# A change to a kernel

A Trainium2 kernel in raw Bass. Each change is traced through the code before it is run; then its result is given, and at the end why.

## The inputs

From the reference program:

~~~python
kernel_name = 'mk_xattn_ffn_d1_seqx_r4_190d19'
~~~

The reference program's inputs, by name, type and shape:

~~~text
x: float32 [16, 256, 256]
ctx_1024: float32 [16, 256, 256]
L0_xattn_Wq: float32 [256, 16, 64]
L0_xattn_bq: float32 [16, 64]
L0_xattn_Wk: float32 [256, 16, 64]
L0_xattn_bk: float32 [16, 64]
L0_xattn_Wv: float32 [256, 16, 64]
L0_xattn_bv: float32 [16, 64]
L0_xattn_Wo: float32 [16, 64, 256]
L0_xattn_bo: float32 [256]
L0_ffn_wq: float32 [256, 256]
L0_ffn_bq: float32 [256]
L0_ffn_wk: float32 [256, 256]
L0_ffn_bk: float32 [256]
L0_ffn_wv: float32 [256, 256]
L0_ffn_bv: float32 [256]
L0_ffn_wo: float32 [256, 256]
L0_ffn_bo: float32 [256]
L0_ffn_ln1_g: float32 [256]
L0_ffn_ln1_b: float32 [256]
L0_ffn_ln2_g: float32 [256]
L0_ffn_ln2_b: float32 [256]
L0_ffn_wr: float32 [256, 8]
L0_ffn_w1: float32 [8, 256, 1024]
L0_ffn_b1: float32 [8, 1024]
L0_ffn_w2: float32 [8, 1024, 256]
L0_ffn_b2: float32 [8, 256]
~~~

## The kernel

This version passes the check below. Parts that the changes do not touch are left out, as marked.

~~~python
from contextlib import ExitStack
import concourse.bass as bass
from concourse import mybir
F32 = mybir.dt.float32
F32R = mybir.dt.float32r
BF16 = mybir.dt.bfloat16
I32 = mybir.dt.int32
U32 = mybir.dt.uint32
ALU = mybir.AluOpType
ACT = mybir.ActivationFunctionType
AX_X = mybir.AxisListType.X
P = 128
# ... lines 13 to 15 left out
def xattn_moe(nc, x, ctx, Wq, bq, Wk, bk, Wv, bv, Wo, bo, swq, sbq, swk, sbk, swv, sbv, swo, sbo,
              g1, b1n, g2, b2n, wr, w1, b1, w2, b2, out):
    B, S, D = x.shape
    _, H, HD = Wq.shape
    E, _, F = w1.shape
    T = B * S
    C = -(-T // 4)
    KD, TT = D // P, S // P
    HT = H * HD // P
    SD = D // H
    GX, GY = H // 2, H // 4
# ... lines 27 to 29 left out
    assert S == 256 and D == 256 and HD == 64 and SD == 16 and H == 16 and E == 8 and C == 1024
    SPARE = 256
    n2_d = nc.dram_tensor("n2_rows", (T, D), F32).ap()
    gates_d = nc.dram_tensor("gate_rows", (T * 2, 1), F32).ap()
    route_d = nc.dram_tensor("route_rows", (B, P, TT * 16), F32).ap()
    qk_d = [nc.dram_tensor(f"self_{n}_rows", (H, 3, SD, S), F32).ap() for n in "qk"]
    slot_d = [nc.dram_tensor(f"slot_tokens_{j}", (E * C, 1), I32).ap() for j in range(2)]
    whole = ExitStack()
    with whole:
        def sem(name):
            return whole.enter_context(nc.semaphore(name))
# ... lines 41 to 46 left out
        Op = [psum(f"attn_out{k}") for k in range(2)]
        Dn = [psum(f"dense{k}") for k in range(2)]
# ... lines 49 to 53 left out
        g2c, b2c = keep("g2c", [P, KD]), keep("b2c", [P, KD])
        part_a = ExitStack()
        def sa(name, shape, dt=F32):
            return part_a.enter_context(nc.sbuf_tensor(name, shape, dt))
# ... lines 58 to 64 stand in the diff
        QT, KT = sa("QT", [P, HT, S]), sa("KT", [P, HT, S])
        Vx = sa("Vx", [P, TT, H, HD])
# ... lines 67 to 73 stand in the diff
        SQ, SK = sa("self_q", [P, HT, S], F32R), sa("self_k", [P, HT, S], F32R)
        Vs = sa("Vs", [P, TT, H, 2 * SD])
# ... lines 76 to 84 stand in the diff
        bqc, bkc = sa("bqc", [P, HT]), sa("bkc", [P, HT])
        columns = sa("columns", [P, 4, KD])
        sbqc, sbkc, g1c, b1c = (columns[:, k, :] for k in range(4))
        wrs = sa("wrs", [P, KD, E])
        nm = sa("neg_max", [P, TT, H])
        nmy = sa("self_neg_max", [P, TT, H])
        bvc, sbvc = nmy[:, 0, 0:HT], nmy[:, 0, HT:HT + KD]
        my = sa("shift_rows", [P, S])
        spare_ids, no_ids = (OY[:, k, 0:E * C // P].bitcast(I32) for k in range(2))
        by_tile = sa("by_tile", [P, 4, TT])
        neghalf, tok_f, rs_zn, rs_xn = (by_tile[:, k, :] for k in range(4))
        den, rcx, rcy = sa("den", [P, 2, 4]), sa("rcx", [P, 2, 4]), sa("rcy", [P, TT * 4])
        st = sa("ln_st", [P, TT, 6])
        zs, xs = ((st, sa(f"mv_{n}", [P, TT, 2]), rs) for n, rs in (("z_n1", rs_zn), ("x_n2", rs_xn)))
        stats = {"z": zs, "n1": zs, "x": xs, "n2": xs}
        R = sa("route", [P, TT, 16])
        mr = sa("masked_ranks", [P, TT, 2, E])
        eq, m1 = mr[:, 0, :, :], mr[:, 1, :, :]
        L2 = sa("L2", [P, TT, E])
        M = sa("masks", [P, TT, 2, E], BF16)
        slot, oob = L2[:, :, 0:2], L2[:, :, 2:4]
        slot_u = sa("slot_u", [P, TT, 2], U32)
        tok_i = sa("tok_i", [P, TT], I32)
# ... lines 108 to 111 left out
        w1s, w2s = sc("w1s", [P, KD, F]), sc("w2s", [P, FT, D])
        W1 = [(sc(f"W1h{k}", [P, KD, F], F32R), sc(f"W1l{k}", [P, KD, F], F32R)) for k in range(2)]
        W2 = [(sc(f"W2h{k}", [P, FT, D], F32R), sc(f"W2l{k}", [P, FT, D], F32R)) for k in range(2)]
        b1e = [sc(f"b1e{k}", [P, FT]) for k in range(2)]
        b2e = [sc(f"b2e{k}", [P, D]) for k in range(2)]
        Xg = [sc(f"Xg{k}", [P, 2, D]) for k in range(4)]
        XTf = sc("XTf", [P, KD, 256])
        XT = [(sc(f"XTh{k}", [P, KD, 256], F32R), sc(f"XTl{k}", [P, KD, 256], F32R)) for k in range(2)]
        hid = [sc(f"hid{k}", [P, 2, 256]) for k in range(2)]
        HT_ = [(sc(f"Hh{k}", [P, FT, 256], F32R), sc(f"Hl{k}", [P, FT, 256], F32R)) for k in range(2)]
        ys = [sc(f"ys{k}", [P, 2, D]) for k in range(2)]
# ... lines 123 to 139 left out
        ld_qkb, ld_small, ld_x, ld_c, ld_r = sem("ld_qkb"), sem("ld_small"), sem("ld_x"), sem("ld_c"), sem("ld_r")
# ... lines 141 to 146 left out
        mv_done = {n: sem(f"mv_{n}") for n in ("x", "z", "n1", "n2")}
        rs_done = {n: sem(f"rs_{n}") for n in ("x", "z", "n1", "n2")}
        rs_link = {n: sem(f"rs_link_{n}") for n in ("x", "z", "n1", "n2")}
        bn_link = {n: sem(f"bn_link_{n}") for n in ("x", "z", "n1", "n2")}
        ln_done = {n: sem(f"ln_{n}") for n in ("x", "z", "n1", "n2")}
        dense_full, dense_hi, dense_free = ([sem(f"dense{k}_{n}") for k in range(2)] for n in ("full", "hi", "free"))
        scoresT_full, scoresT_free = ([sem(f"scoresT{k}_{n}") for k in range(2)] for n in ("full", "exp"))
        scores_full, scores_free = ([sem(f"scores{k}_{n}") for k in range(2)] for n in ("full", "free"))
        negy_full, moved = sem("negy_full"), sem("moved")
        x_max_done, p_norm = sem("x_max_done"), sem("p_norm")
# ... lines 157 to 163 stand in the diff
        qk_stored = [[sem(f"stored_{n}{t}") for t in range(KD)] for n in "qk"]
        qk_placed = [[sem(f"placed_{n}{c}") for c in range(4)] for n in "qk"]
        shift_placed = sem("shift_placed")
        ld_self = sem("ld_self")
# ... lines 168 to 170 left out
        def split(src, w):
            return [(src, w[0], w[1])]
        def wide(buf):
            return buf.rearrange("p (k n) -> p k n", k=KD)
# ... lines 175 to 190 left out
        def first(b, n=1):
            return isinstance(b, int) and b < n
# ... lines 193 to 213 left out
        def has(b):
            return not isinstance(b, int) or 0 <= b < B
# ... lines 216 to 229 left out
        DENSE = [("P3bT", -3), ("v01", 0), ("v11", 0), ("logits", -3), ("T0", 1), ("T1", 1), ("q0", 1), ("P2T", -1),
# ... lines 231 to 234 left out
        dbank = {job: n % 2 for n, (job, _) in enumerate(DENSE)}
# ... lines 236 to 245 left out
        def dense(job):
            return Dn[dbank[job]]
        def is_full(job, i):
            return dense_full[dbank[job]], D_USE[dbank[job]].upto(job, i)
        def has_hi(job, i):
            return dense_hi[dbank[job]], D_HI[dbank[job]].upto(job, i)
        def is_free(job, i):
            return dense_free[dbank[job]], D_USE[dbank[job]].upto(job, i)
# ... lines 254 to 258 left out
        def wait_dense(pe, job, i):
            wait_before(pe, dense_free[dbank[job]], D_USE[dbank[job]].upto(job, i))
# ... lines 261 to 263 left out
        def bank(ps, n=2):
            return ps[:, :].rearrange("p (a c) -> p a c", a=n)
        ROWS = (slice(0, 64), slice(64, 128))
        def three(pe, outp, lhs, rhs, a, b, start, stop):
            pe.matmul(outp, a(lhs[0]), b(rhs[0]), start=start, stop=False)
            pe.matmul(outp, a(lhs[1]), b(rhs[0]), start=False, stop=False)
            return pe.matmul(outp, a(lhs[0]), b(rhs[1]), start=False, stop=stop)
        def project_3(pe, job, lhs, rhs):
            for j in range(2):
                for k in range(KD):
                    last = three(pe, bank(dense(job))[:, j, :], lhs, rhs, lambda m: m[:, k, j * P:(j + 1) * P],
                                 lambda m: m[:, k, :], k == 0, k == KD - 1)
            last.then_inc(dense_full[dbank[job]], 1)
        def project_f32(pe, job, lhs, rhs):
            for j in range(2):
                for k in range(KD):
                    last = pe.matmul(bank(dense(job))[:, j, :], lhs[:, k, j * P:(j + 1) * P], rhs[:, k, :],
                                     start=k == 0, stop=k == KD - 1)
            last.then_inc(dense_full[dbank[job]], 1)
        def pe_transpose_in(pe, src, dst):
            for t in range(TT):
                for k in range(KD):
                    last = pe.transpose(bank(dst)[:, k, t * P:(t + 1) * P], src[:, t, k * P:(k + 1) * P], ident[:, :])
            return last
        def pe_project(pe, job, w, act_t, t0):
            for j in range(2):
                for k in range(KD):
                    last = three(pe, bank(dense(job))[:, j, :], w, act_t,
                                 lambda m, k=k, j=j: m[:, k, (t0 + j) * P:(t0 + j + 1) * P],
                                 lambda m, k=k: m[:, k, :], k == 0, k == KD - 1)
            last.then_inc(dense_full[dbank[job]], 1)
        def pe_T(pe, i, n):
            b, job = i + 1, f"T{n}"
            if not has(b):
                return
            wait_dense(pe, job, i)
            if n == 0:
# ... lines 301 to 307 stand in the diff
                return
            wait_dense(pe, job, i)
            if n == 0:
                pe.wait_ge(*is_free("T0" if kind == "q" else "T1", i))
                if first(b):
                    pe.wait_ge(w_lo, 1 if kind == "q" else 2)
            pe_project(pe, job, *((Wqs, zT) if kind == "q" else (Wks, cT)), 2 * n)
        def pe_v(pe, i, n, half):
# ... lines 316 to 319 left out
            if first(b):
                pe.wait_ge(w_lo, 3)
            for k in range(KD):
                last = three(pe, dense(job)[:, :], cT, Wvs, lambda m: m[:, k, n * P:(n + 1) * P],
                             lambda m: m[:, k, half * 512:(half + 1) * 512], k == 0, k == KD - 1)
            last.then_inc(dense_full[dbank[job]], 1)
        def x1_batch(i, t):
            return i + 1 if t < 2 else i
        def pe_X1(pe, i, t):
# ... lines 329 to 336 left out
            for q in range(TT):
                at = slice(q * P, (q + 1) * P)
                for s, rows in enumerate(ROWS):
                    last = pe.matmul(bank(Sn[s])[:, q, :], QT[rows, t, at], KT[rows, t, :], start=True, stop=True)
# ... lines 341 to 344 left out
        def pe_Y1(pe, i, t):
# ... lines 346 to 353 left out
            for q in range(TT):
                for s in range(2):
                    rows = slice(64 * s, 64 * s + 3 * SD)
                    last = pe.matmul(bank(Sn[s])[:, q, :], SQ[rows, t, q * P:(q + 1) * P], SK[rows, t, :],
# ... lines 358 to 369 left out
        def pe_XT(pe, i, p):
            if not has(i):
                return
            pe.wait_ge(p_norm, i * GX + p + 1)
# ... lines 374 to 381 left out
        def pe_Y2(pe, i, u):
# ... lines 383 to 390 left out
            for j in range(2):
                for s in range(2):
                    rows = slice(64 * s, 64 * s + 3 * SD + 1)
                    last = pe.matmul(bank(Sp[s])[:, j, :], SK[rows, 2 * g + j, k * P:(k + 1) * P],
# ... lines 395 to 397 left out
        def pe_XAV(pe, i, p):
# ... lines 399 to 404 left out
            if p == GX // 2:
                for job in ("v01", "v11"):
                    pe.wait_ge(*is_free(job, i))
            wait_some(pe, ot_ready, b * GX + p)
            for s in range(2):
                pe.wait_ge(scoresT_free[s], ST_USE.upto(f"X{p}", i))
            for k in range(TT):
                for s, rows in enumerate(ROWS):
                    last = pe.matmul(Op[0][rows, 0:S], Vx[:, k, 2 * p + s, :], PT[:, s, k * S:(k + 1) * S],
# ... lines 414 to 416 left out
        def pe_YAV(pe, i, u):
# ... lines 418 to 427 left out
            for j in range(4):
                pe.matmul(Op[1][32 * j:32 * j + 32, 0:S], Vs[:, k, 4 * g + j, :],
                          PT[:, 2 + 2 * (u % 2) + j % 2, j // 2 * S:(j // 2 + 1) * S], start=k == 0, stop=k == TT - 1)\
                    .then_inc(y2_av, 1)
        def pe_YT(pe, i, g):
# ... lines 433 to 437 left out
            for q in range(TT):
                last = pe.transpose(dense(job)[:, q * P:(q + 1) * P], OY[:, g % 2, q * P:(q + 1) * P], ident[:, :])
            last.then_inc(dense_full[dbank[job]], 1)
        def pe_XO(pe, i, q, half):
            if not has(i):
                return
            if q == 0 and half == 0:
# ... lines 445 to 456 stand in the diff
            if not has(i - 1):
# ... lines 458 to 464 stand in the diff
            wait_dense(pe, job, i)
            if job == "P2q":
                pe.wait_ge(norm_halves, i)
                if first(i - 1):
# ... lines 469 to 473 left out
        def pe_P3aT(pe, i):
# ... lines 475 to 478 left out
            pe_transpose_in(pe, O2, dense("P3aT")).then_inc(dense_full[dbank["P3aT"]], 1)
        def pe_P3am(pe, i):
# ... lines 481 to 484 left out
            project_f32(pe, "P3am", O2T, swos)
        def pe_P3bT(pe, i):
# ... lines 487 to 489 left out
            pe.wait_ge(ln_done["n2"], i - 2)
            pe_transpose_in(pe, n2, dense("P3bT")).then_inc(dense_full[dbank["P3bT"]], 1)
        def pe_logits(pe, i):
# ... lines 493 to 496 left out
            for t in range(TT):
                for k in range(KD):
                    last = pe.matmul(dense("logits")[:, t * E:(t + 1) * E], tf[:, k, t * P:(t + 1) * P], wrs[:, k, :],
                                     start=k == 0, stop=k == KD - 1)
            last.then_inc(dense_full[dbank["logits"]], 1)
        def pe_ranks(pe, i):
# ... lines 503 to 509 left out
            o = dense("ranks")
# ... lines 511 to 513 left out
            pe.matmul(o[:, 16:32], ones_b[:, :], mm[0], start=False, stop=False)
            last = pe.matmul(o[:, 16:32], ones_b[:, :], macc[:, :], start=False, stop=True)
            last.then_inc(dense_full[dbank["ranks"]], 1)
        def pe_biases(pe):
# ... lines 518 to 524 stand in the diff
                                 start=t == 0, stop=t == KD - 1)
            last.then_inc(bias_full, 1)
        cnt_full, idsT_full = sem("cnt_full"), sem("idsT_full")
# ... lines 528 to 546 left out
        TB, MB, YB = Sp[0], [Sp[1], Sn[0], Sn[1], Op[0]], [Op[1], Dn[0]]
# ... lines 548 to 552 left out
        def c_T(pe, j, k):
# ... lines 554 to 556 left out
            if not (first(j) and k == 0):
                pe.wait_ge(xtf_ready, g)
            for q in range(2):
                for d in range(KD):
                    last = pe.transpose(bank(TB)[:, d, q * P:(q + 1) * P], Xg[r][:, q, d * P:(d + 1) * P], ident[:, :])
            last.then_inc(cx_full, 1)
        def c_M1(pe, j, k):
# ... lines 564 to 567 left out
            for c in range(4):
                if not (first(j) and k == 0):
                    pe.wait_ge(relu_done, g * 4 + c - 3)
                for i2 in range(2):
                    f = 2 * c + i2
                    for d in range(KD):
                        last = three(pe, bank(MB[c])[:, i2, :], W1[e2], XT[k % 2], lambda m: m[:, d, f * P:(f + 1) * P],
                                     lambda m: m[:, d, :], d == 0, d == KD - 1)
# ... lines 576 to 706 left out
        def _(act):
            def split_hi(tensors):
                for n in tensors:
                    act.wait_ge(ld_w[n], 16)
                    for src, h, _ in weight_parts[n][1]:
                        last = act.activation(h, src, ACT.Copy, scale=XS if n == 0 else 1.0)
                    last.then_inc(w_hi, 1)
            def T(i, n):
# ... lines 715 to 717 left out
                act.wait_ge(*is_full(job, i))
                act.activation((zT, cT)[n][0], bank(dense(job)), ACT.Copy).then_inc(dense_hi[dbank[job]], 1)
            def q(i, n):
# ... lines 721 to 723 left out
                act.wait_ge(*is_full(job, i))
                for j in range(2):
                    last = act.activation(QT[:, 2 * n + j, :], bank(dense(job))[:, j, :], ACT.Identity,
                                          bias=bqc[:, 2 * n + j:2 * n + j + 1])
                last.then_inc(dense_free[dbank[job]], 1)
            def v(i, n, half):
# ... lines 730 to 732 left out
                act.wait_ge(*is_full(job, i))
                act.activation(Vx[:, n, half * 8:half * 8 + 8, :],
                               dense(job)[:, :].rearrange("p (h c) -> p h c", c=HD), ACT.Copy)\
                   .then_inc(dense_free[dbank[job]], 1)
            def neg_y(i, half):
# ... lines 738 to 741 left out
                act.activation(my[0:H // 2, :].bitcast(F32R), Sn[0][0:H // 2, 0:S], ACT.Copy).then_inc(scores_free[0], 1)
            def x_exp(i, t):
# ... lines 744 to 747 left out
                for s in range(2):
# ... lines 749 to 754 left out
                    for q in range(TT):
                        last = act.activation(PN[:, r, s, q, :], bank(Sn[s])[:, q, :], ACT.Exp, bias=nm[:, q, h:h + 1],
                                              accum_out=den[:, r, 2 * s + q:2 * s + q + 1])
                    last.then_inc(scores_free[s], 1)
            def xt_out(i, p):
# ... lines 760 to 762 left out
                wait_some(act, x2_av, (i * GX + p) * 2)
                act.activation(PT[:, 0, :], Sp[0][:, :], ACT.Copy).then_inc(scoresT_free[0], 1)
            def ot(i, p):
# ... lines 766 to 772 stand in the diff
                    return
                for s in range(2):
                    act.wait_ge(scoresT_full[s], ST_USE.upto(f"Y{u}", i))
                    wait_some(act, y2_av, b * 32 + 4 * (u - 1))
                    act.activation(PT[:, 2 + 2 * (u % 2) + s, :], Sp[s][:, :], ACT.Exp, scale=YS).then_inc(scoresT_free[s], 1)
            def affine(job, g, c):
                for k in range(KD):
                    last = act.activation(tf[:, k, :], bank(dense(job))[:, k, :], ACT.Identity, scale=g[:, k:k + 1],
                                          bias=c[:, k:k + 1])
                return last
            def P3bT(i):
                if not has(i - 3):
                    return
                act.wait_ge(*is_full("P3bT", i))
                affine("P3bT", g2c, b2c).then_inc(dense_free[dbank["P3bT"]], 1)
            def P2T(i):
                if not has(i - 1):
                    return
                act.wait_ge(*is_full("P2T", i))
                affine("P2T", g1c, b1c).then_inc(dense_free[dbank["P2T"]], 1)
            def P2(i, job):
                if not has(i - 1):
                    return
                act.wait_ge(*is_full(job, i))
                if job == "P2v":
                    act.activation(Vs[:, :, :, 0:SD], dense(job)[:, :].rearrange("p (t h r) -> p t h r", t=TT, r=SD),
                                   ACT.Copy).then_inc(dense_free[dbank[job]], 1)
                    return
                parts, bias = (q_parts, sbqc) if job == "P2q" else (k_parts, sbkc)
                if has(i - 2):
                    for t in range(KD):
                        act.wait_ge(qk_stored[job == "P2k"][t], (i - 1) * 48)
                for j in range(2):
                    last = act.activation(parts[0][:, j, :], bank(dense(job))[:, j, :], ACT.Identity,
                                          bias=bias[:, j:j + 1])
                last.then_inc(dense_hi[dbank[job]], 1)
            def P3aT(i):
                if not has(i - 2):
                    return
                act.wait_ge(*is_full("P3aT", i))
                act.activation(O2T[:, :, :], bank(dense("P3aT")), ACT.Copy).then_inc(dense_free[dbank["P3aT"]], 1)
# ... lines 814 to 827 left out
            def body(i):
# ... lines 829 to 878 left out
                if first(i):
                    act.wait_ge(ld_self, 80)
# ... lines 881 to 884 left out
            def weights(e, e2):
# ... lines 886 to 888 left out
                act.activation(W1[e2][0][:, :, :], w1s[:, :, :], ACT.Copy).then_inc(we_hi, 1)
# ... lines 890 to 892 left out
                act.activation(W2[e2][0][:, :, :], w2s[:, :, :], ACT.Copy).then_inc(we_hi, 1)
# ... lines 894 to 902 left out
            def relu(j, k):
# ... lines 904 to 906 left out
                for c in range(5):
# ... lines 908 to 915 left out
                    if c:
                        act.wait_ge(relu_done, g * 4 + c)
                        if c == 1 and not (first(j) and k < 2):
                            act.wait_ge(m2_full, g - 1)
                        act.activation(HT_[k % 2][0][:, 2 * c - 2:2 * c, :], hid[(c - 1) % 2][:, :, :],
                                       ACT.Copy).then_inc(h_hi, 1)
# ... lines 922 to 937 left out
        def _(dve):
            def f32(ap):
                return ap.bitcast(F32)
            def split_lo(tensors):
                for n in tensors:
                    dve.wait_ge(w_hi, n + 1)
                    for src, h, low in weight_parts[n][1]:
                        if n == 0:
                            last = dve.scalar_tensor_tensor(low, src, XS, f32(h), ALU.mult, ALU.subtract)
                        else:
                            last = dve.tensor_tensor(low, src, f32(h), ALU.subtract)
                    last.then_inc(w_lo, 1)
            def ln_stats(n, src, b):
                st, mv, _ = stats[n]
                for t in range(TT):
                    last = dve.bn_stats(st[:, t, :], src[:, t, :])
# ... lines 954 to 958 left out
            def ln_apply(n, src, dst, b):
                _, mv, rs = stats[n]
                dve.wait_ge(rs_done[n], b + 1)
                for t in range(TT):
                    last = dve.tensor_scalar(dst[:, t, :], src[:, t, :], mv[:, t, 0:1], rs[:, t:t + 1],
                                             ALU.subtract, ALU.mult)
                last.then_inc(ln_done[n], 1)
            def lnx_stats(b):
                if not has(b):
                    return
                dve.wait_ge(ld_x, b * 16 + 16)
# ... lines 970 to 976 stand in the diff
                dve.wait_ge(*is_free("XOm", b))
                ln_stats("z", xb, b)
            def lnz_apply(b):
# ... lines 980 to 982 left out
                ln_apply("z", xb, z, b)
            def ln1_stats(b):
                if not has(b):
                    return
                dve.wait_ge(ln_done["z"], b + 1)
# ... lines 988 to 994 stand in the diff
                dve.wait_ge(*is_free("P3am", b + 2))
                ln_stats("n2", zk, b)
            def ln2_apply(b):
# ... lines 998 to 1000 left out
                ln_apply("n2", zk, n2, b)
            def T_lo(i, n):
# ... lines 1003 to 1007 left out
                dve.tensor_tensor(m[1], bank(dense(job)), f32(m[0]), ALU.subtract)\
                   .then_inc(dense_free[dbank[job]], 1)
            def k(i, n):
# ... lines 1011 to 1013 left out
                dve.wait_ge(*is_full(job, i))
                for t in (2 * n, 2 * n + 1):
                    last = dve.tensor_scalar(KT[:, t, :], bank(dense(job))[:, t % 2, :], bkc[:, t:t + 1], None, ALU.add)
                last.then_inc(dense_free[dbank[job]], 1)
            def x_max(i, t):
                if not has(x1_batch(i, t)):
                    return
                for s in range(2):
                    dve.wait_ge(scores_full[s], S_MAX.upto(f"X{t}", i))
                    dve.tensor_reduce(nm[:, :, 2 * t + s], bank(Sn[s]), AX_X, ALU.max, negate=True)\
                       .then_inc(x_max_done, 1)
            def y_max(i, t):
                if not has(y1_batch(i, t)):
                    return
                for s in range(2):
                    dve.wait_ge(scores_full[s], S_MAX.upto(f"Y{t}", i))
                    dve.tensor_reduce(nmy[:, :, HT * (t // 4) + 4 * s + t % 4], bank(Sn[s]), AX_X, ALU.max,
# ... lines 1031 to 1037 left out
            def xt_out(i, p, heads=(1,)):
                if not has(i):
                    return
                for s in heads:
# ... lines 1042 to 1047 stand in the diff
                    return
                dve.wait_ge(y2_av, b * 32 + 8 * g + 8)
                if first(b) and g == 0:
                    for a in zeroed:
                        dve.wait_ge(a, 16)
                if has(b - 1) or g > 1:
                    before = (f"YT{g - 2}", i) if g > 1 else (f"YT{g + 2}", i - 1)
                    dve.wait_ge(*is_full(*before))
                dve.tensor_copy(OY[:, g % 2, :], Op[1][:, 0:S]).then_inc(oy_out, 1)
            def ynorm(i, g):
# ... lines 1058 to 1060 left out
                dve.wait_ge(*is_full(job, i))
                o = bank(dense(job))[:, 0, :].rearrange("p (q a c) -> p q a c", q=TT, a=4)
                r = rcy[:, :].rearrange("p (q a) -> p q a", q=TT)
                if not first(i, 3) or g:
# ... lines 1065 to 1068 left out
                dve.tensor_tensor(O2[:, :, g * 4 * SD:(g + 1) * 4 * SD].rearrange("p q (a c) -> p q a c", a=4),
                                  o[:, :, :, 0:SD], r.unsqueeze(3).to_broadcast([P, TT, 4, SD]),
                                  ALU.mult).then_inc(dense_free[dbank[job]], 1)
            def XO_add(i):
# ... lines 1073 to 1075 left out
                dve.wait_ge(*is_full("XOm", i))
                dve.tensor_tensor(xb[:, :, :], bank(dense("XOm")), xb[:, :, :], ALU.add)\
                   .then_inc(dense_free[dbank["XOm"]], 1)
            def norm_split(i):
                if not has(i - 1):
                    return
                dve.wait_ge(*is_free("P2T", i))
                dve.tensor_copy(nT[0][:, :, :], tf[:, :, :]).then_inc(norm_hi, 1)
                dve.wait_ge(norm_hi, i)
                dve.tensor_tensor(nT[1][:, :, :], tf[:, :, :], f32(nT[0][:, :, :]), ALU.subtract)\
                   .then_inc(norm_halves, 1)
            def P2_lo(i, job):
# ... lines 1088 to 1091 left out
                for j in range(2):
                    last = dve.scalar_tensor_tensor(parts[1][:, j, :], bank(dense(job))[:, j, :],
                                                    bias[:, j:j + 1], f32(parts[0][:, j, :]),
                                                    ALU.add, ALU.subtract)
                last.then_inc(dense_free[dbank[job]], 1)
            def z1_add(i):
# ... lines 1098 to 1100 left out
                dve.wait_ge(*is_full("P3am", i))
                dve.tensor_tensor(zk[:, :, :], bank(dense("P3am")), zk[:, :, :], ALU.add)\
                   .then_inc(dense_free[dbank["P3am"]], 1)
# ... lines 1104 to 1107 left out
            def router(b, part):
# ... lines 1109 to 1112 left out
                if part == 0:
                    dve.wait_ge(*is_full("logits", b + 3))
                    if not first(b):
                        dve.wait_ge(st_r, b * 16)
                    dve.tensor_copy(R[:, :, 0:E], dense("logits")[:, 0:TT * E].rearrange("p (t e) -> p t e", e=E))\
                       .then_inc(dense_free[dbank["logits"]], 1)
# ... lines 1119 to 1135 left out
            def ranks(b, part):
# ... lines 1137 to 1139 left out
                if part == 0:
                    dve.wait_ge(*is_full("ranks", b + 3))
                    dve.wait_ge(masks_ready, b + 1)
                    dve.tensor_tensor(mr[:, :, :, :], dense("ranks")[:, 0:32].rearrange("p (t a e) -> p t a e", t=TT, a=2),
                                      M[:, :, :, :], ALU.mult).then_inc(dense_free[dbank["ranks"]], 1)
# ... lines 1145 to 1150 left out
                elif part == 1:
                    link(dve.tensor_scalar(slot[:, :, :], R[:, :, 10:12], -float(C), float(E * C), ALU.mult, ALU.add))
                    link(dve.tensor_tensor(slot[:, :, 0], slot[:, :, 0], R[:, :, 8], ALU.add))
                    link(dve.scalar_tensor_tensor(slot[:, :, 1], slot[:, :, 1], float(C - 1), R[:, :, 9],
                                                  ALU.add, ALU.subtract))
                else:
                    link(dve.tensor_scalar(oob[:, :, :], R[:, :, 8:10], float(C), FAR, ALU.is_ge, ALU.mult))
                    link(dve.tensor_tensor(slot[:, :, :], slot[:, :, :], oob[:, :, :], ALU.add))
                    if not first(b):
                        dve.wait_ge(scattered, b * 64)
                    link(dve.tensor_copy(tok_i[:, :], tok_f[:, :]))
                    link(dve.tensor_scalar(tok_f[:, :], tok_f[:, :], float(S), None, ALU.add))
# ... lines 1163 to 1188 left out
            def body(i):
# ... lines 1190 to 1192 left out
                if first(i):
                    dve.wait_ge(bias_full, 1)
                    dve.tensor_tensor(bo_r[:, :], Op[1][:, 0:D], bo_r[:, :], ALU.add)
                    dve.tensor_tensor(sbo_r[:, :], Op[1][:, D:2 * D], sbo_r[:, :], ALU.add).then_inc(bias_ready, 1)
# ... lines 1197 to 1202 stand in the diff
                T_lo(i, 0)
                T_lo(i, 1)
# ... lines 1205 to 1210 stand in the diff
                norm_split(i)
                k(i, 0)
# ... lines 1213 to 1218 stand in the diff
                xt_out(i, 3)
                ynorm(i, 0)
                P2_lo(i, "P2k")
# ... lines 1222 to 1227 stand in the diff
                ynorm(i, 1)
# ... lines 1229 to 1234 stand in the diff
                ranks(i - 3, 0)
                x_max(i, 7)
# ... lines 1237 to 1242 stand in the diff
                ynorm(i, 2)
                x_max(i, 0)
# ... lines 1245 to 1256 stand in the diff
                y_max(i, 4)
                ln2_apply(i - 2)
                XO_add(i)
                if first(i):
                    dve.wait_ge(sw_hi, 1)
                    for src, (h, low) in sw_parts:
                        last = dve.tensor_tensor(low[:, :, :], src[:, :, :].bitcast(F32), f32(h[:, :, :]), ALU.subtract)
# ... lines 1264 to 1277 left out
            link(dve.tensor_tensor(tabf[:, 0, :], tabf[:, 0, :], tabf[:, 1, :], ALU.subtract))
# ... lines 1279 to 1289 left out
            def gates():
# ... lines 1291 to 1293 left out
                dve.tensor_tensor(ex[:, :, :], Rv[:, :, 0:E], over(v1, NT), ALU.subtract).then_inc(exb_in, 1)
                dve.tensor_tensor(bb[2][:, :], v2, v1, ALU.subtract).then_inc(exb_in, 1)
# ... lines 1296 to 1313 left out
            def weights(e, e2):
                dve.wait_ge(we_hi, e * 2 + 1)
                dve.tensor_tensor(W1[e2][1][:, :, :], w1s[:, :, :], f32(W1[e2][0][:, :, :]),
                                  ALU.subtract).then_inc(we_lo, 1)
                dve.wait_ge(we_hi, e * 2 + 2)
                dve.tensor_tensor(W2[e2][1][:, :, :], w2s[:, :, :], f32(W2[e2][0][:, :, :]),
                                  ALU.subtract).then_inc(we_lo, 1)
            def xt_split(j, k):
# ... lines 1322 to 1327 left out
                dve.tensor_tensor(XT[r][1][:, :, :], XTf[:, :, :], f32(XT[r][0][:, :, :]),
                                  ALU.subtract).then_inc(xt_ready, 1)
            def hid_lo(j, k):
                g = j * 8 + k
                for c in range(4):
                    dve.wait_ge(h_hi, g * 4 + c + 1)
                    o = slice(2 * c, 2 * c + 2)
                    dve.tensor_tensor(HT_[k % 2][1][:, o, :], hid[c % 2][:, :, :], f32(HT_[k % 2][0][:, o, :]),
                                      ALU.subtract).then_inc(h_ready, 1)
# ... lines 1337 to 1365 left out
        def _(pool):
# ... lines 1367 to 1414 left out
            def xb_bias(b):
# ... lines 1416 to 1420 left out
                pool.tensor_tensor(xb[:, :, :], xb[:, :, :], both(bo_r), ALU.add).then_inc(xb_ready, 1)
# ... lines 1422 to 1427 left out
            def keep_copies(b):
# ... lines 1429 to 1433 left out
                pool.tensor_copy(xh[:, :, :], xb[:, :, :]).then_inc(xk_ready, 1)
# ... lines 1435 to 1496 left out
            def add_y(j, k):
                g, r = j * 8 + k, k % 2
                hold(pool, y_ready, g + 1)
                if not (first(j) and k == 0):
# ... lines 1501 to 1510 left out
            def body_c(j):
                for k in range(8):
# ... lines 1513 to 1519 left out
                    elif not first(j):
# ... lines 1521 to 1526 left out
        def _(sp):
            def small(dst, src):
                sp.dma_start(dst, src, allow_slow_non_contiguous=True).then_inc(ld_small, 16)
# ... lines 1530 to 1534 left out
            def tokens(a, b):
                return rows(a.rearrange("(b s) d -> b s d", s=S), b)
            def load_x(b):
                sp.dma_start(xt[:, :, :], rows(x, b)).then_inc(ld_x, 16)
            def load_c(b):
                sp.dma_start(ct[:, :, :], rows(ctx, b)).then_inc(ld_c, 16)
            def load_r(b):
                sp.dma_start(xb[:, :, :], rows(x, b)).then_inc(ld_r, 16)
            load_x(0)
            load_c(0)
            def load_weights(tensors):
                for n in tensors:
                    (dst, src), _ = weight_parts[n]
                    sp.dma_start(dst, src).then_inc(ld_w[n], 16)
            load_weights(range(3))
# ... lines 1550 to 1556 stand in the diff
            small(sbo_r[:, :], sbo.partition_broadcast(P))
            for src, dst in ((sbq, sbqc), (sbk, sbkc), (sbv, sbvc)):
                small(dst[:, :], src.rearrange("(t p) -> p t", p=P))
            for src, dst in ((g1, g1c), (b1n, b1c), (g2, g2c), (b2n, b2c)):
# ... lines 1561 to 1567 stand in the diff
            sp.wait_ge(spare_ready, 1)
            for a, ids in enumerate((no_ids, spare_ids)):
                sp.dma_start(slot_d[a].rearrange("(p c) a -> p (c a)", p=P), ids).then_inc(zeroed[a], 16)
            sp.dma_start(out[T:T + SPARE, :].rearrange("(t p) d -> p t d", p=P), O2[:, :, :]).then_inc(spare_zeroed, 16)
# ... lines 1572 to 1578 left out
            def move_held(i):
# ... lines 1580 to 1582 left out
                if has(b - 1):
                    hold(sp, st_base, b * 16)
                    hold(sp, ln_done["n2"], b)
# ... lines 1586 to 1589 left out
            def store_qk(i, n):
# ... lines 1591 to 1594 left out
                for t in range(KD):
                    for k in range(3):
                        sp.dma_start(qk_d[n].rearrange("(t h) b r q -> t b h r q", t=KD)[t, k],
                                     pt[order[k]][:, t, :].bitcast(F32)).then_inc(qk_stored[n][t], 16)
            def place_qk(i, c):
# ... lines 1600 to 1606 left out
                for n, dst in enumerate((SQ, SK)):
                    sp.wait_ge(qk_stored[n][c // 2], b * 48 + 48)
                    for s in range(2):
                        sp.dma_start(dst[64 * s:64 * s + 3 * SD, at, :].bitcast(F32),
                                     qk_d[n].rearrange("(t s) b r q -> s (b r) t q", s=2)[s][:, at, :])\
                            .then_inc(qk_placed[n][c], 16)
            def body(i):
                move_held(i)
# ... lines 1615 to 1620 stand in the diff
                place_qk(i, 0)
                place_qk(i, 1)
                if has(i):
# ... lines 1624 to 1632 stand in the diff
                    sp.dma_start(route_d[i - 3] if isinstance(i, int) else
                                 route_d[bass.ds(i - 3, 1), :, :].rearrange("a p c -> (a p) c"),
                                 R[:, :, :].rearrange("p t c -> p (t c)")).then_inc(st_r, 16)
                place_qk(i, 3)
                place_shifts(i, 0)
                if has(i - 2):
                    sp.wait_ge(ln_done["n2"], i - 1)
# ... lines 1640 to 1656 left out
            def load_expert(e, e2):
                if not first(e):
                    sp.wait_ge(we_lo, e * 2 - 1)
                sp.dma_start(w1s[:, :, :], at(w1, e, "a (k p) f -> p (a k) f")).then_inc(ld_w1, 16)
                if not first(e):
                    sp.wait_ge(we_lo, e * 2)
                sp.dma_start(w2s[:, :, :], at(w2, e, "a (f p) d -> p (a f) d")).then_inc(ld_w2, 16)
                if not first(e, 2):
# ... lines 1665 to 1702 left out
~~~

## The check

Each version is built for the chip and then run in the instruction-level simulator with its race detector on. The run must end, and the outputs must be finite and agree with the reference within bounds. A version can fail by a data race, a semaphore race, a deadlock, NaN or inf, wrong values, a read of memory that it has not written, or a refusal by the build. The simulator fills memory that was never written with NaN and refuses most reads of bytes that still belong to an earlier tile.

## Change 1, to the kernel above

~~~diff
--- before.py
+++ after.py
@@ -58,7 +58,7 @@
         def pair(name, shape):
             return sa(name + "_hi", shape, F32R), sa(name + "_lo", shape, F32R)
         Wqs, Wks, Wvs = (pair(n, [P, KD, H * HD]) for n in ("Wq", "Wk", "Wv"))
-        Wos = sa("Wo", [P, HT, D])
+        Wos = pair("Wo", [P, HT, D])
         swos = sa("swo", [P, KD, D])
         swqs, swks, swvs = (pair(n, [P, KD, D]) for n in ("swq", "swk", "swv"))
         nT = pair("norm_T", [P, KD, S])
@@ -67,7 +67,7 @@
         ZC = sa("inputs_T", [P, 8, S], F32R)
         zT = ZC[:, 0:2, :], ZC[:, 2:4, :]
         cT = ZC[:, 4:6, :], ZC[:, 6:8, :]
-        OT = sa("OT", [P, HT, S])
+        OT = pair("OT", [P, HT, S])
         q_parts, k_parts = pair("q_parts", [P, KD, S]), pair("k_parts", [P, KD, S])
         PN = sa("P_rows", [P, 2, 2, TT, S])
         PT = sa("PT", [P, 6, TT * S])
@@ -76,9 +76,11 @@
         OY = sa("self_out_T", [P, 2, S])
         O2 = sa("O2", [P, TT, D])
         tf = sa("affine_T", [P, KD, S])
-        O2T = sa("O2T", [P, KD, S])
-        xt, ct, tn, xb = (sa(n, [P, TT, D]) for n in ("xt", "ct", "tn", "xb"))
+        O2T = tf
+        xt, ct, xb = (sa(n, [P, TT, D]) for n in ("xt", "ct", "xb"))
+        n1 = O2
         four = sa("rows", [P, 4 * TT, D])
+        Wo_f = four[:, :, :]
         z, zk, xk, n2 = (four[:, TT * k:TT * k + TT, :] for k in range(4))
         zh, xh = sa("z_held", [P, TT, D]), sa("x_held", [P, TT, D])
         bo_r, sbo_r = sa("bo_r", [P, D]), sa("sbo_r", [P, D])
@@ -157,7 +159,8 @@
         x2_av, y2_av = sem("x2_av"), sem("y2_av")
         rec_x, rec_y = sem("rec_x"), sem("rec_y")
         oy_out = sem("oy_out")
-        ot_ready = sem("ot_ready")
+        ot_hi, ot_ready = sem("ot_hi"), sem("ot_ready")
+        wo_hi, wo_lo = sem("wo_hi"), sem("wo_lo")
         bq_scaled = sem("bq_scaled")
         xb_ready, zk_ready, xk_ready, base_ready = sem("xb_ready"), sem("zk_ready"), sem("xk_ready"), sem("base_ready")
         st_base, st_n2, st_r = sem("st_base"), sem("st_n2"), sem("st_r")
@@ -301,7 +304,7 @@
                 pe.wait_ge(ln_done["x"], b + 1)
             else:
                 pe.wait_ge(ld_c, (b + 1) * 16)
-            pe_transpose_in(pe, (tn, ct)[n], dense(job)).then_inc(dense_full[dbank[job]], 1)
+            pe_transpose_in(pe, (xt, ct)[n], dense(job)).then_inc(dense_full[dbank[job]], 1)
         def pe_qk(pe, i, kind, n):
             b, job = i + 1, f"{kind}{n}"
             if not has(b):
@@ -445,12 +448,12 @@
                 wait_dense(pe, "XOm", i)
                 pe.wait_ge(ot_ready, i * GX + GX // 2)
                 if first(i):
-                    pe.wait_ge(ld_self, 80)
+                    pe.wait_ge(wo_lo, 1)
             if q == 0 and half == 1:
                 pe.wait_ge(ot_ready, i * GX + GX)
             for t in range(half * HT // 2, (half + 1) * HT // 2):
-                last = pe.matmul(bank(dense("XOm"))[:, q, :], OT[:, t, q * P:(q + 1) * P], Wos[:, t, :],
-                                 start=t == 0, stop=t == HT - 1)
+                last = three(pe, bank(dense("XOm"))[:, q, :], OT, Wos, lambda m: m[:, t, q * P:(q + 1) * P],
+                             lambda m: m[:, t, :], t == 0, t == HT - 1)
             if q == TT - 1 and half == 1:
                 last.then_inc(dense_full[dbank["XOm"]], 1)
         def pe_P2T(pe, i):
@@ -458,7 +461,7 @@
                 return
             wait_dense(pe, "P2T", i)
             pe.wait_ge(ln_done["n1"], i)
-            pe_transpose_in(pe, tn, dense("P2T")).then_inc(dense_full[dbank["P2T"]], 1)
+            pe_transpose_in(pe, n1, dense("P2T")).then_inc(dense_full[dbank["P2T"]], 1)
         def pe_P2(pe, i, job):
             if not has(i - 1):
                 return
@@ -518,7 +521,7 @@
             pe.wait_ge(ld_small, 16 * SMALL)
             pe.wait_ge(ld_self, 80)
             for t in range(HT):
-                pe.matmul(Op[1][:, 0:D], bvc[:, t:t + 1].to_broadcast([P, P]), Wos[:, t, :],
+                pe.matmul(Op[1][:, 0:D], bvc[:, t:t + 1].to_broadcast([P, P]), Wo_f[:, t, :],
                           start=t == 0, stop=t == HT - 1)
             for t in range(KD):
                 last = pe.matmul(Op[1][:, D:2 * D], sbvc[:, t:t + 1].to_broadcast([P, P]), swos[:, t, :],
@@ -766,7 +769,11 @@
                 if not has(i):
                     return
                 act.wait_ge(x2_av, (i * GX + p) * 2 + 2)
-                act.activation(OT[:, p, :], Op[0][:, 0:S], ACT.Copy).then_inc(ot_ready, 1)
+                if first(i) and p == 0:
+                    act.wait_ge(ld_self, 80)
+                    act.activation(Wos[0][:, :, :], Wo_f, ACT.Copy).then_inc(wo_hi, 1)
+                    act.wait_ge(wo_lo, 1)
+                act.activation(OT[0][:, p, :], Op[0][:, 0:S], ACT.Copy).then_inc(ot_hi, 1)
             def y_exp(i, u):
                 b = i - 2
                 if not has(b):
@@ -970,7 +977,7 @@
                 ln_stats("x", xt, b)
             def lnx_apply(b):
                 if has(b):
-                    ln_apply("x", xt, tn, b)
+                    ln_apply("x", xt, xt, b)
             def lnz_stats(b):
                 if not has(b):
                     return
@@ -988,7 +995,7 @@
                 ln_stats("n1", z, b)
             def ln1_apply(b):
                 if has(b):
-                    ln_apply("n1", z, tn, b)
+                    ln_apply("n1", z, n1, b)
             def ln2_stats(b):
                 if not has(b):
                     return
@@ -1042,6 +1049,14 @@
                     dve.wait_ge(scoresT_full[s], ST_USE.upto(f"X{p}", i))
                     wait_some(dve, x2_av, (i * GX + p) * 2)
                     dve.tensor_copy(PT[:, s, :], Sp[s][:, :]).then_inc(scoresT_free[s], 1)
+            def ot_lo(i, p):
+                if not has(i):
+                    return
+                if first(i) and p == 0:
+                    dve.wait_ge(wo_hi, 1)
+                    dve.tensor_tensor(Wos[1][:, :, :], Wo_f, f32(Wos[0][:, :, :]), ALU.subtract).then_inc(wo_lo, 1)
+                dve.wait_ge(ot_hi, i * GX + p + 1)
+                dve.tensor_tensor(OT[1][:, p, :], Op[0][:, 0:S], f32(OT[0][:, p, :]), ALU.subtract).then_inc(ot_ready, 1)
             def y_out_T(i, g):
                 b = i - 2
                 if not has(b):
@@ -1197,6 +1212,7 @@
                 lnz_apply(i - 1)
                 router(i - 3, 0)
                 x_rec(i, 2)
+                ot_lo(i, 0)
                 ln1_stats(i - 1)
                 y_max(i, 5)
                 xt_out(i, 1)
@@ -1205,6 +1221,7 @@
                 x_max(i, 3)
                 ln1_apply(i - 1)
                 x_rec(i, 3)
+                ot_lo(i, 1)
                 y_out_T(i, 0)
                 y_max(i, 6)
                 xt_out(i, 2)
@@ -1213,6 +1230,7 @@
                 x_max(i, 4)
                 router(i - 3, 1)
                 x_rec(i, 4)
+                ot_lo(i, 2)
                 P2_lo(i, "P2q")
                 y_max(i, 7)
                 router(i - 3, 2)
@@ -1222,6 +1240,7 @@
                 x_max(i, 5)
                 router(i - 3, 3)
                 x_rec(i, 5)
+                ot_lo(i, 3)
                 y_out_T(i, 1)
                 lnx_stats(i + 2)
                 xt_out(i, 4)
@@ -1229,6 +1248,7 @@
                 x_max(i, 6)
                 lnx_apply(i + 2)
                 x_rec(i, 6)
+                ot_lo(i, 4)
                 y_max(i, 0)
                 k(i, 1)
                 xt_out(i, 5)
@@ -1237,6 +1257,7 @@
                 ranks(i - 3, 1)
                 k(i, 2)
                 x_rec(i, 7)
+                ot_lo(i, 5)
                 y_out_T(i, 2)
                 y_max(i, 1)
                 xt_out(i, 6)
@@ -1245,12 +1266,14 @@
                 k(i, 3)
                 ranks(i - 3, 2)
                 x_rec(i, 0)
+                ot_lo(i, 6)
                 y_out_T(i, 3)
                 y_max(i, 2)
                 xt_out(i, 7)
                 ynorm(i, 3)
                 x_max(i, 1)
                 x_rec(i, 1)
+                ot_lo(i, 7)
                 y_max(i, 3)
                 z1_add(i)
                 ln2_stats(i - 2)
@@ -1550,7 +1573,7 @@
             for dst, src in ((bqc, bq), (bkc, bk)):
                 sp.dma_start(dst[:, :], src.rearrange("(t a) d -> (a d) t", a=2), allow_slow_non_contiguous=True)\
                     .then_inc(ld_qkb, 16)
-            sp.wait_ge(ln_done["x"], 1)
+            sp.wait_ge(*is_full("T0", -1))
             load_x(1)
             small(bvc[:, :], bv.rearrange("(t a) d -> (a d) t", a=2))
             small(bo_r[:, :], bo.partition_broadcast(P))
@@ -1561,7 +1584,7 @@
                 small(dst[:, :], src.rearrange("(k p) -> p k", p=P))
             small(wrs[:, :, :], wr.rearrange("(k p) e -> p k e", p=P))
             assert count[0] == SMALL, count[0]
-            for dst, src in ((Wos[:, :, :], Wo.rearrange("h d n -> (h d) n")), (swos[:, :, :], swo),
+            for dst, src in ((Wo_f[:, :, :], Wo.rearrange("h d n -> (h d) n")), (swos[:, :, :], swo),
                              *((m[:, :, :].bitcast(F32), w) for (m, _), w in zip(sw_parts, (swq, swk, swv)))):
                 sp.dma_start(dst, by_row(src)).then_inc(ld_self, 16)
             sp.wait_ge(pool_rest, 1)
@@ -1615,6 +1638,9 @@
                 if has(i + 2):
                     sp.wait_ge(*is_full("T1", i))
                     load_c(i + 2)
+                    if has(i):
+                        sp.wait_ge(*is_full("T0", i))
+                        load_x(i + 2)
                 store_qk(i, 0)
                 place_shifts(i, 1)
                 store_qk(i, 1)
@@ -1624,9 +1650,6 @@
                     if has(i - 1):
                         sp.wait_ge(xk_ready, i)
                     load_r(i)
-                if has(i + 3):
-                    sp.wait_ge(ln_done["x"], i + 3)
-                    load_x(i + 3)
                 place_qk(i, 2)
                 if has(i - 3):
                     sp.wait_ge(slots_ready, i - 2)
~~~

### Trace

1. Inventory, in diff order.
- Wo and OT become hi/lo F32R pairs.
- O2T becomes an alias of tf, tn is dropped, n1 is an alias of O2, and Wo_f views `four` (z, zk, xk, n2).
- New semaphores: ot_hi, wo_hi, wo_lo.
- T0 transposes xt. XO uses `three` and waits wo_lo. P2T reads n1. The bias matmul reads Wo_f.
- ACT `ot` writes Wos[0] once and OT[0]. DVE `ot_lo` writes Wos[1] and OT[1] and increments ot_ready.
- lnx_apply works in place on xt. ln1_apply writes n1.
- Eight ot_lo calls enter the DVE body.
- SP: load_x(1) waits for T0(-1), Wo is loaded into Wo_f, and load_x(i+2) waits for T0(i), replacing load_x(i+3).

2. Does SBUF hold it? Growth is 8192 + 8192 - 2048 - 2048 = 12288 bytes per partition. In bytes the visible part_a buffers are:
- Wq/Wk/Wv 49152, Wo 16384, swo 2048, sw pairs 12288, nT 4096: 83968.
- ZC 8192, QT/KT 16384, Vx 8192, OT 16384, parts 8192: 141312.
- PN 8192, PT 12288, SQ/SK 16384, Vs 4096: 182272.
- OY, O2, tf 6144; xt, ct, xb 6144; four 8192; held 4096; bias rows 2048; my 1024: 209920.
- Small tiles bqc through tok_i: 1032. g2c and b2c: 16. Total 210968.

The Trainium skill's SBUF page gives about 208 KiB usable, so about 1,900 bytes remain for the `keep` tiles of lines 49 to 53. Those are left out, so the total cannot be closed. An identity of 512 and some bf16 constants would fit.

3. Wo staging. `four` is [P, 8, 256], which matches HT = 8. Can z overwrite it before it has been read? z is first written by `lnz_apply(i - 1)` at i=1. PE's bias read precedes bias_full. ACT reads Wo_f in ot(0,0) after `act.wait_ge(ld_self, 80)`, and DVE reads it in ot_lo(0,0), one body before z. n2 is first written at i=2. On the printed lines staging is clean; the pool and move_held writes to zk and xk are partly left out.

4. OT protocol at i=0, p=0. ACT waits x2_av >= 2, writes Wos[0], and increments wo_hi to 1. DVE waits wo_hi 1, writes Wos[1], and increments wo_lo to 1. ACT then writes OT[0] and increments ot_hi to 1. DVE waits ot_hi 1, reads Op[0] and increments ot_ready to 1. XAV(1) waits ot_ready 1 before overwriting Op[0], so both readers are finished and they never read the bank together. At p=7, ot_ready is 8, which XO's second half needs. At i=1, p=0 the DVE wait is 9, equal to the ninth increment.

5. XO numerics. `three` has start only on its first product at t=0 and stop on its last at t=7. Later products accumulate within the same column range. Its lambdas are called at once, so t and q are current. Wos[1] is complete by wo_lo >= 1. Legal F32R operands on both sides.

6. Does ot_lo deadlock DVE? ot_lo(i,0) needs XAV(0) and ACT ot(0). In the old order `xt_out(i, 1)` already waited for x2_av of XAV(0), two calls later. The calls now held behind ot_lo(i,0) are ln1_stats and y_max(i,5). A cycle would close, for example, if PE placed X1(3) before XAV(0), or ACT placed x_exp(3) before ot(0). The PE and ACT bodies are left out, so no cycle can be shown.

7. In-place xt. The tensor_scalar has identical input and output patterns. SP reloads batch i+2 after `is_full("T0", i)`, which means PE has read batch i+1. DVE lnx_stats(i+2) waits ld_x (i+3)*16: at i=0, 48, met by x(0), x(1), x(2). T0(0) comes early in the body, before T_lo(i,0), and does not need lnx_stats(2). In the prologue SP waits for T0(-1), which needs x(0) normalised. Whether pe_biases, which needs later SP loads, precedes T0(-1) on PE is left out.

8. O2T as tf. ACT writes tf in P3bT, P2T and P3aT. DVE norm_split(i) reads tf before ynorm(i,3), and P3aT's transpose needs ynorm's O2, so ACT's P3aT write follows that read. P3am(i) reads tf on PE, and the later P3bT(i+1) or P2T(i+1) transpose follows it there. The Trainium skill's TensorE page says matmuls complete in program order. This alias holds.

9. n1 as O2, steady state. ln1_apply(i-1) writes O2. P2T(i) reads it. norm_split waits `is_free("P2T", i)` before ynorm(i,0) writes O2. In the other direction z1_add(i) waits for P3am, after P3aT read O2, and ln1_apply(i) is in body i+1. Both directions are ordered by these DVE waits, which stand ahead of the later writes.

10. n1 as O2, first trip. Who else uses O2? SP's setup has `sp.dma_start(out[T:T + SPARE, :]..., O2[:, :, :]).then_inc(spare_zeroed, 16)`: a DMA reads O2 and its completion raises spare_zeroed. Before the change the first DVE write of O2 was ynorm(2,0). Now it is `ln_apply("n1", z, n1, b)` with b=0 at i=1, one body earlier. That function is printed in full and waits only `rs_done["n1"] >= 1`. The ln1_stats lines wait ln_done["z"].

11. Does another chain carry spare_zeroed to i=1? The analogous guard on OY, `for a in zeroed: dve.wait_ge(a, 16)`, sits under `first(b) and g == 0` in y_out_T, hence i=2. ynorm's guard lines 1065 to 1068 are left out and also run only from i=2. The pool fill of O2 is ordered: SP waited spare_ready before later issuing load_r(0), whose data leads to z. The DMA's own read is not: SP issues it and moves on. The skill's DMA page says the completion semaphore is the ordering a kernel author has, and completion is not FIFO per issuing engine. No printed line at i=0 or i=1 waits spare_zeroed, and the diff adds none.

12. Weighing. Numerics, the OT handshake, xt reuse and the tf alias hold. Space and the PE and ACT interleaving cannot be settled from the printed lines. The concrete exposure is ln1_apply(0) writing O2 while the setup DMA reading O2 is unordered with it. That gap is independent of timing for a detector, unless a left-out line waits spare_zeroed before i=1. The forecast is a data race on O2.

Verdict before the run: it fails with a data race (chance of passing: 38 in 100).

### Result

The version passed the check. It also gave the right result on a Trainium2 chip.

## Why change 1 passed

A near version failed with a data race:

~~~text
RaceCondition: Single-core race (core 0)
READ(xt) without proper synchronization with prior op WRITE(xt) that updates ld_x to 48, but this READ only waited on ld_x >= 32. The prior op is SDMA packets on HWDGE queue of SP (qSPDynamicHW) engines 0,1,2,3,4,5,6,7,8,9,10,11,12,13,14,15 (#28 on engine 0).
Prior Instruction I-15880 :  SP DMACopy wait:S[dense0_full]>=1 out=[dt.float32@xt_set:[[512, 128], [256, 2], [1, 256]]] in=[dt.float32@in_x_set+65536:[[256, 128], [32768, 2], [1, 256]]] queue=qSPDynamicHW mode=Copy oob_is_err=True cce_op=AluOpType.bypass single_packet=False ant_dge_precooked=True  update:S[ld_x]+=16
[cut]
~~~

From that version to this one:

~~~diff
--- before.py
+++ after.py
@@ -1639,5 +1639,5 @@
                     sp.wait_ge(*is_full("T1", i))
                     load_c(i + 2)
-                    if has(i + 1):
+                    if has(i):
                         sp.wait_ge(*is_full("T0", i))
                         load_x(i + 2)
~~~

The easiest place to break was `xt`. It is now loaded, normalised in place by `ln_apply("x", xt, xt, b)` and transposed by T0, with one buffer for every batch. Each batch must be loaded exactly once, because `lnx_stats` counts loads with `dve.wait_ge(ld_x, b * 16 + 16)`.

The prologue already issues `load_x(0)` and, after `sp.wait_ge(*is_full("T0", -1))`, `load_x(1)`. The line `if has(i):` skips body(-1), so the loop's first load is `load_x(2)` at i=0, after T0(0) has read batch 1. `ld_x` then reads 16, 32, 48 for batches 0, 1, 2.

The near version had `if has(i + 1):`, true at i=-1. SP waited for T0(-1) again and issued `load_x(1)` a second time. The message's prior write fits: wait `dense0_full` >= 1, source offset 65536 (one batch of 256 x 256 elements, so batch 1), `ld_x` raised to 48. The read waited only on 32, the count that `lnx_stats(1)` waits for, since 1 * 16 + 16 = 32; the message is cut before it names the reader.

The deciding rule is in the code, with the message confirming it: the wait counts one load per batch. The Trainium skill's DMA page adds that a DMA's data is known to have landed only once its semaphore increment is complete.

The trace in hindsight. Steps 11 and 12 went wrong; the code facts in step 10 are right. Step 12 called "ln1_apply(0) writing O2 while the setup DMA reading O2 is unordered with it" the concrete exposure. It assumed that no wait on `spare_zeroed` reaches DVE before i=1, because no printed line shows one. The race detector found no such race in the passing version. Printed code shows a route for such an order: SP issues `load_r(0)` after that DMA, and its data leads to z, then n1. Step 11 cited the DMA page only for completion. The same page says that, within one queue of one SDMA engine, a later descriptor's completion means an earlier one has finished reading. Both DMAs go out on SP's queue with 128 partitions, and the earlier one only reads O2, so a wait for `load_r(0)` would be enough. The line that waits on `ld_r` is not printed, but a forecast of a race was not warranted.

Step 7 counted correctly: 48 at i=0 is met by x(0), x(1), x(2). It never ran body(-1), where the guard decides whether the prologue's `load_x(1)` is repeated. `if has(i):` together with `load_x(i + 2)` shows that it is not.

Step 6 leaves only `ln1_stats` and `y_max` between `ot_lo` and `xt_out`, which is right. The byte sums in step 2 recount correctly.

To carry over. When a load moves between a prologue and a loop body whose waits count loads per batch, run the guard on the first body, including i=-1, and check that each batch is loaded once and that the semaphore value matches each reader's wait.
